# A change to a kernel

A Trainium2 kernel in raw Bass. Each change is traced through the code before it is run; then its result is given, and at the end why.

## The inputs

From the reference program:

~~~python
kernel_name = 'mk_sandwich_d1_jaxref_r8_5de0bf'
~~~

The reference program's inputs, by name, type and shape:

~~~text
L0_attn_x: float32 [4, 1024, 128]
L0_attn_ln_g: float32 [128]
L0_attn_ln_b: float32 [128]
L0_attn_wq: float32 [128, 1024]
L0_attn_bq: float32 [1024]
L0_attn_wk: float32 [128, 1024]
L0_attn_bk: float32 [1024]
L0_attn_wv: float32 [128, 1024]
L0_attn_bv: float32 [1024]
L0_attn_w0: float32 [1024, 128]
L0_attn_b0: float32 [128]
L0_ffn_router_w: float32 [8, 128]
L0_ffn_lora_down: float32 [8, 16, 128]
L0_ffn_lora_up: float32 [8, 128, 16]
~~~

## The kernel

This version passes the check below. Parts that the changes do not touch are left out, as marked.

~~~python
import concourse.bass as bass
from concourse import mybir
from contextlib import ExitStack
def sandwich_kernel(nc, x, ln_gb, w_pairs, qk_bias, bv, w0, b0, router_t, down_t, up_r, out, sums_dram):
    fp32, fp32r, bf16 = mybir.dt.float32, mybir.dt.float32r, mybir.dt.bfloat16
    ALU = mybir.AluOpType
    ACT = mybir.ActivationFunctionType
    AX = mybir.AxisListType
    P = 128
    T, E = x.shape
    B = 4
    S = T // B
    QB = S // P
    HD = w0.shape[0]
    D = 64
    PAIRS = HD // P
    N = B * PAIRS
    HALF = S // 2
    EXPERTS = router_t.shape[1]
    RANK = P // EXPERTS
    EPS = 1e-5
    SCALE = D ** -0.5
    MASKED = -1e30
    TILES = [[(0, 7, 512, 0)], [(0, 6, 512, 0)], [(0, 5, 512, 0)],
             [(0, 1, 256, 0)], [(0, 4, 512, 0)], [(0, 3, 512, 0)], [(0, 2, 384, 0), (0, 0, 128, 384)],
             [(1, 7, 512, 0)], [(1, 6, 384, 0), (1, 4, 128, 384)], [(1, 5, 256, 0)]]
    STEPS = len(TILES)
    T_STEPS = [range(0, 3), range(3, 7), range(7, 10)]
    BLOCKS = [[(0, 512, 512, 0, False)], [(0, 0, 512, 0, True)], [(1, 512, 512, 0, False)],
              [(1, 128, 384, 0, True), (3, 384, 128, 384, True)], [(2, 512, 512, 0, False)], [(3, 512, 512, 0, False)],
              [(2, 256, 256, 0, True), (6, 768, 256, 256, True)],
              [(4, 512, 512, 0, True)], [(5, 640, 384, 0, True), (7, 896, 128, 384, True)]]
    BLOCK_STEPS = len(BLOCKS)
    S_STEPS = [(1, range(3, 6)), (1, range(6, 9)), (2, range(0, 3))]
    ORDER = ["STSTTS", "STTSTTS", "STSTTS"]
    RING = 5
    FIRST = [0, 7]
    LAST = [6, 9]
    SUMMED = [s for s in range(STEPS) if s not in FIRST]
    LAST_SUMS = [(N - 1, 6), (N - 1, 8), (N - 1, 9)]
    def in_width(s):
        return sum(w for _, _, w, _ in TILES[s])
    def fills(t, g):
        found = []
        c, i = divmod(t, PAIRS) if t >= 0 else (0, -1)
        after, before = 1 <= c < B and t < N, 0 <= c < B - 1 and t >= 0
        x, y = ((1, 0), (1, 0), (0, 1))[g]
# ... lines 48 to 71 left out
    USE = {}
# ... lines 73 to 77 left out
            for use, bank in fills(t, g):
                USE[use] = (bank, count[bank])
                count[bank] += 1
    filled[N, 0] = dict(count)
    SPOT, BEFORE, holder = {}, {}, {}
    for t in range(-2, N):
        for g in range(3):
            ahead, blocks = S_STEPS[g]
            scores = [("S", t + ahead, s, h) for s in blocks for h in range(2) if 0 <= t + ahead < N]
            small = [use for use, bank in fills(t, g) if bank == "sc"]
            for user in small + scores if (t, g) == (-1, 2) else scores + small:
                SPOT[user] = len(SPOT) % 3
                BEFORE[user] = holder.get(SPOT[user])
                holder[SPOT[user]] = user
    def halves(n, s, h):
        return 2 * (BLOCK_STEPS * n + s) + h + 1
    ROOT_TIMES = [(1, 1, 0, 1), (2, 0, 2, 0), (3, 2, 1, 1), (4, 1, 3, 0), (7, 2, 4, 0)]
    ctx = ExitStack()
    with ctx:
        def sb(name, shape, dt=fp32):
            return ctx.enter_context(nc.sbuf_tensor(name, shape, dt))
        def ps(name, shape, dt=fp32):
            return ctx.enter_context(nc.psum_tensor(name, shape, dt))
        def sem(name):
            return ctx.enter_context(nc.semaphore(name))
        ident = sb("ident", [P, P])
        ident_bf = sb("ident_bf", [P, P], bf16)
        ident_half = sb("ident_half", [P, 2, P], bf16)
        mask_half = sb("mask_half", [P, 2, P], bf16)
        pick = sb("pick", [P, P], bf16)
        ones = sb("ones", [P, D])
        ln_col = sb("ln_col", [P, 2])
        b0_row = sb("b0_row", [P, E])
        bv_col = sb("bv_col", [P, PAIRS])
        router_sb = sb("router_sb", [P, EXPERTS])
        down_sb = sb("down_sb", [P, P])
        up_sb = sb("up_sb", [P, E])
        up_gated = sb("up_gated", [P, E])
        both_ways = sb("both_ways", [P, E])
        minus_half = sb("minus_half", [P, QB])
        earlier = sb("earlier", [P, EXPERTS, EXPERTS])
        own = sb("own", [P, EXPERTS])
        bias_col = sb("bias_col", [P, PAIRS, 2])
        w0_sb = sb("w0_sb", [P, PAIRS, E])
        wqk_high, wqk_low = (sb(f"wqk_{i}", [P, PAIRS, 2, P], fp32r) for i in ("high", "low"))
        wv_high, wv_low = (sb(f"wv_{i}", [P, PAIRS, P], fp32r) for i in ("high", "low"))
        x_high, x_low = (sb(f"x_{i}", [P, S], fp32r) for i in ("high", "low"))
        q_high, q_low, k_high, k_low = ([sb(f"{n}{i}", [P, S], fp32r) for i in range(3)]
                                        for n in ("q_high", "q_low", "k_high", "k_low"))
        v_sb = [sb(f"v_sb{i}", [P, QB, 2 * P]) for i in range(2)]
        ring = sb("ring", [P, RING, 2, HALF])
        total = sb("total", [P, 2, 2, 2, HALF])
        wt = ring[:].rearrange("p r h q -> p (r h q)")[:, 0:PAIRS * 3 * P].rearrange("p (a b) -> p a b", a=PAIRS)
        bv_wide = total[:, 1, 1].rearrange("p h q -> p (h q)").rearrange("p (a b) -> p a b", b=P)
        least = sb("least", [P, 2, 2 * QB])
        shift = sb("shift", [P, 2, 2, QB], bf16)
        shift_t = sb("shift_t", [32, P], bf16)
        shift_row = [sb(f"shift_row{i}", [P, S], bf16) for i in range(2)]
        sums_row = sb("sums_row", [P, HALF])
        sums = sb("sums", [P, 4, 4])
        inv_sums = sb("inv_sums", [P, 4, 4])
# ... lines 139 to 153 left out
        moments = [sb(f"moments{i}", [P, QB, 4]) for i in range(5)]
        sc = ps("sc", [P, 3, HALF])
        st = [ps(f"st{i}", [P, 2, HALF]) for i in range(2)]
        po = ps("po", [P, HALF])
        s_small, s_const, s_w_high, s_w_low = (sem(n) for n in ("s_small", "s_const", "s_w_high", "s_w_low"))
        s_w = [sem("s_w_first"), sem("s_w_rest")]
        s_x = [sem("s_x_first"), sem("s_x_second")]
# ... lines 161 to 183 left out
        SLOTS = range(-2, N)
        ROOTS = 4
        def reach(eng, semaphore, count):
            if count > 0:
                eng.wait_ge(semaphore, count)
        def at(*use):
            bank, _ = USE[use]
            return sc[:, SPOT[use], :] if bank == "sc" else st[bank][:].rearrange("p h q -> p (h q)")
        def wait_filled(eng, *use):
            bank, index = USE[use]
            eng.wait_ge(s_fill[bank], index + 1)
        def wait_taken(eng, *use):
            bank, index = USE[use]
            eng.wait_ge(s_free[bank], index + 1)
        def root_count(norm, c):
            order = ROOTS
            for b in range(B):
                for _, _, n, ahead in ROOT_TIMES:
                    of = b + 1 if ahead else b - 1
                    if 0 <= of < B and (n > 1 or of > 0):
                        order += 1
                        if (n, of) == (norm, c):
                            return order
        def tile_of(n, s):
            if s in FIRST:
                return total[:, FIRST.index(s), n % 2]
            return ring[:, ring_count(n, s) % RING]
        def ring_count(n, s):
            return n * len(SUMMED) + SUMMED.index(s)
        SUMS = sum(len(TILES[s]) for s in SUMMED)
        def sums_before(s):
            return sum(len(TILES[k]) for k in SUMMED if k < s)
        def half_of(s):
            return TILES[s][0][0]
        @block.sync
        def _(sp):
            flat = sums_dram.rearrange("h p i -> (h p i)").rearrange("(g q) -> g q", g=4)
            def load_x(dst, c, done):
                sp.dma_start(dst[:], x[bass.ds(c * S, S), :].rearrange("(t p) e -> p t e", p=P)).then_inc(done, 16)
            def load_weights(first, count):
                sp.dma_start(wt[:, first:first + count, :],
                             w_pairs[first:first + count, :, :].rearrange("a p n -> p a n")).then_inc(s_w[first > 0], 16)
            def move_shift(n):
                if n < 2:
                    sp.wait_ge(s_zero, 1)
                wait_taken(sp, "m", n, 0)
                reach(sp, s_st, STEPS * (n - 1))
                for h in range(2):
                    sp.dma_start(shift_row[n % 2][h * D:h * D + 2, :], shift_t[h * 16:h * 16 + 16, :]
                                 ).then_inc(s_shift_row, 16)
            def gather_sums(n):
                wait_taken(sp, "sum", n, 0)
                reach(sp, s_inv, n)
                for g in range(4):
                    sp.dma_start(sums[:, g, :], sums_row[32 * g:32 * g + 1, :].rearrange("o (p i) -> o p i", i=4)
                                 ).then_inc(s_sums, 16)
            def spread_sums(n):
                sp.wait_ge(s_inv, n + 1)
                reach(sp, s_inv_row, 32 * n)
                sp.dma_start(flat.rearrange("g (p i) -> p g i", p=P), inv_sums[:]).then_inc(s_inv_out, 16)
                sp.wait_ge(s_inv_out, 16 * (n + 1))
                reach(sp, s_norm, n)
                for h in range(2):
                    sp.dma_start(inv_row[h * D:(h + 1) * D, :].rearrange("d (a q) -> d a q", a=2),
                                 flat.rearrange("(a h) q -> h a q", h=2)[h:h + 1].to_broadcast([D, 2, HALF])
                                 ).then_inc(s_inv_row, 16)
            for half in range(2):
                sp.dma_start(x_a[:, 4 * half:4 * half + 4, :],
                             x[bass.ds(half * HALF, HALF), :].rearrange("(t p) e -> p t e", p=P)).then_inc(s_x[half], 16)
            for dst, src in ((ln_col[:], ln_gb), (bias_col[:], qk_bias.rearrange("a p n -> p a n"))):
                sp.dma_start(dst, src).then_inc(s_cols, 16)
# ... lines 255 to 260 left out
            sp.dma_start(bv_col[:], bv.rearrange("o (a p) -> p (o a)", p=P),
                         allow_slow_non_contiguous=True).then_inc(s_small, 16)
            for t in SLOTS:
                c, i = divmod(t, PAIRS) if t >= 0 else (0, -1)
                if t >= 1:
                    gather_sums(t - 1)
                    spread_sums(t - 1)
                if 0 <= t < N:
# ... lines 269 to 273 left out
                        load_x(x_b, c - 1, s_xb)
                    if t == 0:
                        sp.wait_ge(s_xt, 1)
                        load_x(x_a, 1, s_xa)
                    if i == 6 and c < B - 1:
                        wait_filled(sp, "z", c + 1, 0)
                        load_x(x_a, min(c + 2, B - 1), s_xa)
                if -1 <= t < N - 1:
                    move_shift(t + 1)
            sp.wait_ge(s_res, B - 1)
            sp.dma_start(out[(B - 2) * S:(B - 1) * S, :].rearrange("(t p) e -> p t e", p=P), res_b[:]).then_inc(s_out, 16)
            for a in range(2):
                sp.wait_ge(s_last, a + 1)
                sp.dma_start(out[bass.ds((B - 1) * S + a * HALF, HALF), :].rearrange("(t p) e -> p t e", p=P),
                             y_a[:, 4 * a:4 * a + 4, :]).then_inc(s_out, 16)
            sp.wait_ge(s_out, 16 * (B + 1))
        @block.gpsimd
        def _(pool):
            nc.gpsimd.memset(minus_half[:], -0.5)
            nc.gpsimd.memset(ident[:], 0.0)
            nc.gpsimd.memset(ident_bf[:], 0.0)
            nc.gpsimd.memset(ones[:], 1.0).then_inc(s_const, 1)
            pool.wait_ge(s_const, 1)
            nc.gpsimd.affine_select(out=ident[:], in_=ident[:], compare_op=ALU.not_equal, fill=1.0, base=0,
                                    pattern=[[-1, P]], channel_multiplier=1)
            nc.gpsimd.affine_select(out=ident_bf[:], in_=ident_bf[:], compare_op=ALU.not_equal, fill=1.0, base=0,
                                    pattern=[[-1, P]], channel_multiplier=1).then_inc(s_const, 1)
            nc.gpsimd.memset(ident_half[:], 0.0)
            nc.gpsimd.memset(mask_half[:], 0.0)
            nc.gpsimd.memset(pick[:], 0.0)
            nc.gpsimd.memset(earlier[:], 1.0)
            nc.gpsimd.memset(own[:], 1.0).then_inc(s_const, 1)
            pool_links = [0]
            def pool_link(ins):
                pool_links[0] += 1
                ins.then_inc(s_pool_link, 1)
                pool.wait_ge(s_pool_link, pool_links[0])
            def roots_of(norm, count, part=slice(0, QB)):
                mean, variance, root, moved = (moments[norm][:, part, a:a + 1].rearrange("p t o -> p (t o)") for a in range(4))
                pool.wait_ge(s_var, count)
                pool_link(nc.gpsimd.tensor_tensor(root, variance, minus_half[:, part], ALU.pow))
                nc.gpsimd.tensor_tensor(moved, mean, root, ALU.mult).then_inc(s_root, 1)
            def shifts(n):
                pool.wait_ge(s_least, n + 1)
                if n:
                    wait_filled(pool, "m", n - 1, 0)
                pool_link(nc.gpsimd.tensor_copy(shift[:, :, 0, :], least[:, :, QB:]))
                nc.gpsimd.tensor_tensor(shift[:, :, 1, :], least[:, :, QB:], shift[:, :, 0, :], ALU.subtract).then_inc(s_shift, 1)
            def start_acc(c):
                pool.wait_ge(s_ya, c + 1)
                wait_taken(pool, "c0", 0, 0)
                reach(pool, s_r, c - 1)
                nc.gpsimd.tensor_tensor(acc[c % 2][:], y_a[:], b0_row[:].unsqueeze(1).to_broadcast([P, QB, E]),
                                        ALU.add).then_inc(s_y, 1)
            def add_res(c):
                pool.wait_ge(s_n3, c + 1)
                nc.gpsimd.tensor_tensor(res_b[:], res_b[:], x_b[:], ALU.add).then_inc(s_res, 1)
            def add(n, s):
                half = half_of(s)
                pool.wait_ge(s_exp, STEPS * n + s + 1)
                pool.wait_ge(s_pv, STEPS * n + FIRST[half] + 1)
                for k, (_, _, w, col) in enumerate(TILES[s]):
                    reach(pool, s_add, SUMS * n + sums_before(s) + k)
                    so_far = total[:, half, n % 2, :, 0:w]
                    nc.gpsimd.tensor_tensor(so_far, so_far, tile_of(n, s)[:, :, col:col + w], ALU.add).then_inc(s_add, 1)
            def normalise(n):
                pool.wait_ge(s_inv_row, 32 * (n + 1))
                pool.wait_ge(s_o, 2 * n + 2)
                if n:
                    wait_filled(pool, "out", n - 1, 0)
                nc.gpsimd.tensor_tensor(o_norm[:], o_raw[n % 2][:], inv_row[:], ALU.mult).then_inc(s_norm, 1)
            def low_w(part, pairs):
                pool.wait_ge(s_w_high, part + 1)
                nc.gpsimd.tensor_tensor(wqk_low[:, pairs], wt[:, pairs, 0:2 * P].rearrange("p a (b c) -> p a b c", b=2),
                                        wqk_high[:, pairs].bitcast(fp32), ALU.subtract)
                nc.gpsimd.tensor_tensor(wv_low[:, pairs], wt[:, pairs, 2 * P:],
                                        wv_high[:, pairs].bitcast(fp32), ALU.subtract).then_inc(s_w_low, 1)
            def gate_constants():
                nc.gpsimd.affine_select(out=earlier[:], in_=earlier[:], compare_op=ALU.is_ge, fill=0.0, base=-1,
                                        pattern=[[1, EXPERTS], [-1, EXPERTS]], channel_multiplier=0)
                pool_link(nc.gpsimd.affine_select(out=own[:], in_=own[:], compare_op=ALU.is_ge, fill=0.0, base=0,
                                                  pattern=[[-RANK, EXPERTS]], channel_multiplier=1))
                nc.gpsimd.affine_select(out=own[:], in_=own[:], compare_op=ALU.is_ge, fill=0.0, base=RANK - 1,
                                        pattern=[[RANK, EXPERTS]], channel_multiplier=-1).then_inc(s_const, 1)
            def halves_of_masks():
                pool.wait_ge(s_const, 3)
                for h in range(2):
                    rows = slice(h * D, (h + 1) * D)
                    for a in range(2):
                        nc.gpsimd.affine_select(out=ident_half[rows, a, :], in_=ident_half[rows, a, :],
                                                compare_op=ALU.not_equal, fill=1.0, base=a * D, pattern=[[-1, P]],
                                                channel_multiplier=1)
                        nc.gpsimd.affine_select(out=mask_half[rows, a, :], in_=mask_half[rows, a, :],
                                                compare_op=ALU.is_ge, fill=MASKED, base=-a * D, pattern=[[1, P]],
                                                channel_multiplier=-1)
                    last = nc.gpsimd.affine_select(out=pick[rows, :], in_=pick[rows, :], compare_op=ALU.is_gt, fill=1.0,
                                                   base=-1, pattern=[[0, P]], channel_multiplier=1)
                    if h == 0:
                        pool_link(last)
                last.then_inc(s_const, 1)
                pool.wait_ge(s_const, 4)
            for count, (norm, part) in enumerate(((0, slice(0, 4)), (0, slice(4, 8)), (1, slice(0, 4)), (1, slice(4, 8)))):
                roots_of(norm, count + 1, part)
                if count == 1:
                    low_w(0, slice(0, 2))
            halves_of_masks()
            low_w(1, slice(2, 8))
            gate_constants()
            pool.wait_ge(s_small, 16 * 6)
            nc.gpsimd.tensor_copy(bv_wide, bv_col[:].unsqueeze(2).to_broadcast([P, PAIRS, P])).then_inc(s_bvw, 1)
            for t in SLOTS:
                c, i = divmod(t, PAIRS) if t >= 0 else (0, -1)
                after, before = 1 <= c < B and t < N, 0 <= c < B - 1 and t >= 0
                for g in range(3):
                    for slot, stretch, norm, ahead in ROOT_TIMES:
                        if (slot, stretch) == (i, g) and (before if ahead else after):
                            roots_of(norm, root_count(norm, c + 1 if ahead else c - 1))
                    if (t, g) == (0, 1):
                        start_acc(0)
                    if (i, g) == (0, 2) and c >= 2:
                        add_res(c - 2)
                    if (i, g) == (3, 1) and after:
                        pool.wait_ge(s_xb, 16 * c)
                        pool.wait_ge(s_r, c)
                        nc.gpsimd.tensor_tensor(x_b[:], x_b[:], res_b[:], ALU.add).then_inc(s_x1, 1)
                    if (i, g) == (5, 1) and before:
                        start_acc(c + 1)
                    for s in T_STEPS[g]:
                        if 0 <= t < N and s in SUMMED and (t, s) not in LAST_SUMS:
                            add(t, s)
                        if s == 4 and -1 <= t < N - 1:
                            shifts(t + 1)
# ... lines 406 to 408 left out
            for norm in range(2, 5):
# ... lines 410 to 412 left out
                if norm == 3:
                    add_res(B - 2)
        @block.tensor
        def _(pe):
            made = {}
            def need(semaphore, count):
                if count > made.get(semaphore, 0):
                    made[semaphore] = count
                    pe.wait_ge(semaphore, count)
            def need_taken(*use):
                bank, index = USE[use]
                need(s_free[bank], index + 1)
            def next_use(use):
                bank, index = USE[use]
                need(s_free[bank], index)
                if bank == "sc":
                    next_spot(use)
            def next_spot(user):
                held = BEFORE[user]
                if held is not None and held[0] == "S":
                    need(s_max, halves(*held[1:]))
                elif held is not None:
                    need_taken(*held)
            def turn_four(src, a, bank):
                for j in range(4):
                    last = nc.tensor.transpose(bank[:, j * P:(j + 1) * P], src[:, 4 * a + j, :], ident[:])
                return last
            def project(weight, n):
                b, p = divmod(n, PAIRS)
                if b:
                    need_taken("z", b, 0)
                need(s_w_low, 1 if p < 2 else 2)
                use = ("qk"[weight], n, 0)
                high, low = wqk_high[:, p, weight, :], wqk_low[:, p, weight, :]
                for c in range(2):
                    if not b:
                        need(s_xlow, c + 1)
                    dst, tokens = at(*use)[:, c * HALF:(c + 1) * HALF], slice(c * HALF, (c + 1) * HALF)
                    nc.tensor.matmul(dst, high, x_low[:, tokens], start=True, stop=False)
                    nc.tensor.matmul(dst, low, x_high[:, tokens], start=False, stop=False)
                    last = nc.tensor.matmul(dst, high, x_high[:, tokens], start=False, stop=True)
                return last
            def project_v(n, part):
                b, p = divmod(2 * n, PAIRS)
                if b:
                    need_taken("z", b, 0)
                else:
                    need(s_xlow, 2)
                need(s_w_low, 1 if p < 2 else 2)
                high, low = (w[:, p:p + 2, :].rearrange("p a c -> p (a c)") for w in (wv_high, wv_low))
                for a in range(4):
                    t = 4 * part + a
                    dst, tokens = at("v", n, part)[:, a * 2 * P:(a + 1) * 2 * P], slice(t * P, (t + 1) * P)
                    nc.tensor.matmul(dst, x_low[:, tokens], high, start=True, stop=False)
                    nc.tensor.matmul(dst, x_high[:, tokens], low, start=False, stop=False)
                    last = nc.tensor.matmul(dst, x_high[:, tokens], high, start=False, stop=True)
                return last
            def score(n, s):
                if s == 0:
                    need(s_high, 2 * n + 2)
                if n == 0:
                    need(s_const, 4)
                for h in range(2):
                    next_spot(("S", n, s, h))
                banks = [sc[:, SPOT["S", n, s, h], :] for h in range(2)]
                rows = [slice(h * D, (h + 1) * D) for h in range(2)]
                for i, k0, w, col, diagonal in BLOCKS[s]:
                    for h in range(2):
                        last = nc.tensor.matmul(banks[h][:, col:col + w], q_high[n % 3][rows[h], i * P:(i + 1) * P],
                                                k_high[n % 3][rows[h], k0:k0 + w], start=True, stop=not diagonal)
                    for a in range(2 * diagonal):
                        for h in range(2):
                            last = nc.tensor.matmul(banks[h][:, col:col + P], ident_half[rows[h], a, :],
                                                    mask_half[rows[h], a, :], start=False, stop=(a == 1))
                last.then_inc(s_score, 1)
            def score_t(n, s):
                half = half_of(s)
                if s == 0:
                    need_taken("k", n, 0)
                if s == 0:
                    need(s_shift_row, 32 * n + 32)
                need(s_exp, STEPS * n + s - 1)
                g = 0 if s < 3 else 1 if s < 7 else 2
                need(s_free[s % 2], filled[n, g][s % 2])
                rows = [slice(h * D, (h + 1) * D) for h in range(2)]
                b = n % 3
                pieces = []
                for _, j, w, col in TILES[s]:
                    pieces.append((slice(j * P, (j + 1) * P), slice(half * HALF, half * HALF + w), col, w, j // 4 == half))
                masked = [piece for piece in pieces if piece[4]]
                for i, (_, _, col, w, _) in enumerate(masked):
                    for a in range(2):
                        for h in range(2):
                            nc.tensor.matmul(st[s % 2][:, h, col + w - P:col + w], mask_half[rows[h], a, :],
                                             ident_half[rows[h], a, :], start=(i == 0 and a == 0), stop=False)
                spans = [(queries.stop - P, col + w - P, P) for _, queries, col, w, _ in masked]
                spans += [(queries.start, col, w - P * masks) for _, queries, col, w, masks in pieces if w > P * masks]
                for i, (q0, col, w) in enumerate(spans):
                    for h in range(2):
                        nc.tensor.matmul(st[s % 2][:, h, col:col + w], pick[rows[h], :],
                                         shift_row[n % 2][rows[h], q0:q0 + w], start=(i == 0 and not masked), stop=False)
                for i, (keys, queries, col, w, _) in enumerate(pieces):
                    for part, (k, q) in enumerate(((k_low[b], q_high[b]), (k_high[b], q_low[b]), (k_high[b], q_high[b]))):
                        for h in range(2):
                            last = nc.tensor.matmul(st[s % 2][:, h, col:col + w], k[rows[h], keys], q[rows[h], queries],
                                                    start=False, stop=(part == 2 and i + 1 == len(pieces)))
                last.then_inc(s_st, 1)
            def weigh(n, s):
# ... lines 521 to 524 left out
                if s == 0:
                    need_taken("v", n // 2, 1)
                for k, (_, j, w, col) in enumerate(TILES[s]):
                    for h in range(2):
                        c0 = (n % 2) * P + h * D
                        last = nc.tensor.matmul(po[h * D:(h + 1) * D, 0:w], v_sb[(n // 2) % 2][:, j, c0:c0 + D],
                                                tile_of(n, s)[:, h, col:col + w], start=(s in FIRST),
                                                stop=(s in LAST and k + 1 == len(TILES[s])))
                last.then_inc(s_pv, 1)
            def sum_up(n):
                need(s_add, SUMS * (n + 1))
                for half in range(2):
                    for h in range(2):
                        g = 2 * half + h
                        last = nc.tensor.matmul(at("sum", n, 0)[32 * g:32 * g + 32, :], ones[:, 0:32], total[:, half, n % 2, h, :],
                                                start=True, stop=True)
                return last
            def at_half(banks, t):
                return banks[:, t // 4, t % 4 * P:(t % 4 + 1) * P]
            def sum_last(half, steps):
                if half == 0:
                    need(s_max, 2 * BLOCK_STEPS * N)
                    need(s_add, SUMS * (N - 1) + sums_before(6))
                for s in steps:
                    need(s_exp, STEPS * (N - 1) + s + 1)
                    for k, (_, j, w, col) in enumerate(TILES[s]):
                        for h in range(2):
                            last = nc.tensor.matmul(sc[h * D:(h + 1) * D, half, 0:w], ones[:],
                                                    tile_of(N - 1, s)[:, h, col:col + w], start=(s in FIRST),
                                                    stop=(s in LAST and k + 1 == len(TILES[s])))
                last.then_inc(s_last_sum, 1)
            def turn_shift(n):
                need(s_shift, n + 1)
                return nc.tensor.transpose(at("m", n, 0).bitcast(bf16)[0:32, 0:P], shift[:].rearrange("p h s i -> p (h s i)"),
                                           ident_bf[:])
            def project_out(n):
                need(s_norm, n + 1)
                for t in range(QB):
                    last = nc.tensor.matmul(at("out", n, 0)[:, t * P:(t + 1) * P], o_norm[:, t * P:(t + 1) * P],
                                            w0_sb[:, n % PAIRS, :], start=True, stop=True)
                return last
            def project_up(a, bank):
                for j in range(4):
                    t = 4 * a + j
                    last = nc.tensor.matmul(bank[:, j * P:(j + 1) * P], u_t[:, t * P:(t + 1) * P], both_ways[:],
                                            start=True, stop=True)
                return last
            def fill(use, bank):
                kind, n, part = use
                next_use(use)
# ... lines 575 to 585 left out
                elif kind == "c0":
                    need(s_bvw, 1)
                    need(s_small, 16 * 6)
                    nc.tensor.transpose(dst[:, E:E + P], both_ways[:], ident[:])
                    for p in range(PAIRS):
                        last = nc.tensor.matmul(dst[:, 0:E], bv_wide[:, p, :], w0_sb[:, p, :], start=(p == 0),
                                                stop=(p == PAIRS - 1))
                elif kind == "z":
                    need(s_z, n + 1)
                    for a in range(2):
                        last = turn_four(z_a, a, dst[:, a * HALF:(a + 1) * HALF])
                elif kind == "u":
                    need(s_u, n + 1)
                    for a in range(2):
                        last = turn_four(u_b, a, dst[:, a * HALF:(a + 1) * HALF])
                elif kind == "logit":
                    need(s_first, n + 1)
                    last = nc.tensor.matmul(dst[:, 0:EXPERTS], first_tok[:], router_sb[:], start=True, stop=True)
                elif kind == "mix":
                    need(s_upg, n + 1)
                    last = nc.tensor.matmul(dst[:, 0:E], down_sb[:], up_gated[:], start=True, stop=True)
                elif kind == "up":
                    need_taken("u", n, 0)
                    need_taken("mix", n, 0)
                    for a in range(2):
                        last = project_up(a, dst[:, a * HALF:(a + 1) * HALF])
                last.then_inc(s_fill[bank], 1)
            need(s_const, 2)
            need(s_z0, 1)
            turn_four(z_a, 0, st[0][:, 0, :]).then_inc(s_zt, 1)
            need(s_z, 1)
            turn_four(z_a, 1, st[0][:, 1, :]).then_inc(s_xt, 1)
            for t in SLOTS:
                for g in range(3):
                    if (t, g) == (-1, 2):
                        fill(*fills(t, g)[0])
                    ahead, blocks = S_STEPS[g]
                    blocks, tiles = iter(blocks), iter(T_STEPS[g])
                    for kind in ORDER[g]:
                        s = next(blocks if kind == "S" else tiles)
                        if kind == "S" and 0 <= t + ahead < N:
                            score(t + ahead, s)
                        if kind == "T" and 0 <= t < N:
                            score_t(t, s)
                    for use, bank in fills(t, g)[(t, g) == (-1, 2):]:
                        if bank != "sc" and 0 <= t < N:
                            need(s_exp, STEPS * t + T_STEPS[g][-1] + (bank == T_STEPS[g][-1] % 2))
                        fill(use, bank)
                    if 0 <= t < N:
                        for s in T_STEPS[g]:
# ... lines 636 to 657 left out
            need(s_first, B)
            nc.tensor.matmul(sc[:, 0, 0:EXPERTS], first_tok[:], router_sb[:], start=True, stop=True).then_inc(s_last_logit, 1)
            need(s_upg, B)
            nc.tensor.matmul(sc[:, 2, 0:E], down_sb[:], up_gated[:], start=True, stop=True).then_inc(s_last_down, 1)
            need(s_ut_out, 2)
            need(s_dg, 1)
# ... lines 664 to 666 left out
        def _(act):
            act.wait_ge(s_const, 1)
            nc.scalar.activation(inv_sums[:, 0, 0:1], ones[:, 0:1], ACT.Exp)
            lines = [0]
            def take_z(src, tokens):
                lines[0] += 1
                nc.scalar.activation(src, src, ACT.Identity, bias=ln_col[:, 1:2], scale=ln_col[:, 0:1]).then_inc(s_zt_out, 1)
                act.wait_ge(s_zt_out, lines[0])
                nc.scalar.copy(x_high[:, tokens], src).then_inc(s_xhigh, 1)
            def norm_apply(norm, dst, src, tiles):
                m = moments[norm]
                for t in tiles:
                    last = nc.scalar.activation(dst[:, t, :], src[:, t, :], ACT.Identity, bias=m[:, t, 3:4],
                                                scale=m[:, t, 2:3])
                return last
            low, high = range(4), range(4, 8)
            def before_scores(b, place):
                if place == 6:
                    act.wait_ge(s_root, root_count(0, b))
                    act.wait_ge(s_y, b)
                    norm_apply(0, y_a, x_a, low)
                elif place == 7:
                    norm_apply(0, y_a, x_a, high).then_inc(s_ya, 1)
                elif place == 12:
                    act.wait_ge(s_root, root_count(1, b))
                    norm_apply(1, z_a, y_a, low)
                elif place == 13:
                    norm_apply(1, z_a, y_a, high).then_inc(s_z, 1)
# ... lines 695 to 711 left out
            def exponentials(n, s):
                w = in_width(s)
                act.wait_ge(s_st, STEPS * n + s + 1)
                if s in FIRST:
                    if n > 1:
                        wait_filled(act, "sum", n - 2, 0)
                    elif n == 1:
                        wait_taken(act, "c0", 0, 0)
                else:
                    r = ring_count(n, s) - RING
                    if r >= 0:
                        n0, k = divmod(r, len(SUMMED))
                        act.wait_ge(s_add, SUMS * n0 + sums_before(SUMMED[k]) + len(TILES[SUMMED[k]]))
                        act.wait_ge(s_pv, STEPS * n0 + SUMMED[k] + 1)
                    else:
                        act.wait_ge(s_w_low, 2)
                nc.scalar.activation(tile_of(n, s)[:, :, 0:w], st[s % 2][:, :, 0:w], ACT.Exp,
                                     scale=SCALE).then_inc(s_exp, 1)
            def take_o(n, half):
                act.wait_ge(s_pv, STEPS * n + LAST[half] + 1)
                reach(act, s_norm, n - 1)
                nc.scalar.copy(o_raw[n % 2][:, half * HALF:(half + 1) * HALF], po[:]).then_inc(s_o, 1)
            def spread_first():
                nc.scalar.copy(first_tok[:], u_t[:, 0:1].to_broadcast([P, P])).then_inc(s_first, 1)
            def exp_logits(c):
                act.wait_ge(s_lm, c + 1)
                nc.scalar.activation(gate[:, 2, :], gate[:, 0, :], ACT.Exp, bias=gate[:, 1, 0:1]).then_inc(s_ge, 1)
            def gate_up(c):
                if c == 0:
                    act.wait_ge(s_small, 16 * 6)
                act.wait_ge(s_gate, c + 1)
                nc.scalar.activation(up_gated[:], up_sb[:], ACT.Copy, scale=gate[:, 7, 0:1]).then_inc(s_upg, 1)
            def take(use, bank):
                kind, n, part = use
                if kind not in ("q", "k", "v", "m", "sum", "z", "u", "mix"):
                    return
                wait_filled(act, *use)
                src = at(*use)
                if kind in ("q", "k"):
                    dst, w = (q_high, 0) if kind == "q" else (k_high, 1)
                    reach(act, s_st, STEPS * (n - 2))
                    nc.scalar.activation(dst[n % 3][:], src, ACT.Identity,
# ... lines 754 to 783 left out
            act.wait_ge(s_zt, 1)
            take_z(st[0][:, 0, :], slice(0, HALF))
            act.wait_ge(s_xt, 1)
            take_z(st[0][:, 1, :], slice(HALF, S))
            for t in SLOTS:
                c, i = divmod(t, PAIRS) if t >= 0 else (0, -1)
                after = 1 <= c < B and t < N
                for g in range(3):
# ... lines 792 to 823 left out
            for a in range(2):
                act.wait_ge(s_last_turn, a + 1)
                nc.scalar.copy(u_t[:, a * HALF:(a + 1) * HALF], st[1][:, a, :]).then_inc(s_ut_out, 1)
                if a == 0:
                    act.wait_ge(s_ut_out, 1)
                    spread_first()
            exp_logits(b)
            gate_up(b)
            act.wait_ge(s_last_down, 1)
            nc.scalar.copy(both_ways[:], sc[:, 2, 0:E]).then_inc(s_dg, 1)
            for a, tiles in enumerate((low, high)):
                act.wait_ge(s_root, count + 5 + a)
                norm_apply(4, y_a, y_a, tiles).then_inc(s_last_f, 1)
        @block.vector
        def _(dve):
            links = [0]
            def link(ins):
                links[0] += 1
                ins.then_inc(s_link, 1)
                dve.wait_ge(s_link, links[0])
            def norm_stats(norm, src, tiles):
                m = moments[norm]
                for t in tiles:
                    last = nc.vector.bn_stats(stats[norm][:, t, :], src[:, t, :])
                link(last)
                for t in tiles:
                    last = nc.vector.bn_aggr(m[:, t, 0:2], stats[norm][:, t, :])
                link(last)
                mean, variance = (m[:, tiles[0]:tiles[-1] + 1, a:a + 1].rearrange("p t o -> p (t o)") for a in range(2))
                nc.vector.tensor_scalar(mean, mean, -1.0, None, ALU.mult)
                return nc.vector.tensor_scalar(variance, variance, EPS, None, ALU.add)
            def maxima(n, s):
                dve.wait_ge(s_score, BLOCK_STEPS * n + s + 1)
                if s == 0:
                    reach(dve, s_least, n)
                if s == 6:
                    reach(dve, s_shift, n)
                for h in range(2):
                    bank = sc[:, SPOT["S", n, s, h], :]
                    if s == 6:
                        last = nc.vector.tensor_reduce(least[:, h, 5:15:9], bank.rearrange("p (a k) -> p a k", a=2), AX.X,
                                                       ALU.max, negate=True)
                    else:
                        for i, k0, w, col, diagonal in BLOCKS[s]:
                            a = 2 * i + diagonal if i < 4 else i + 8
                            last = nc.vector.tensor_reduce(least[:, h, a:a + 1], bank[:, col:col + w], AX.X, ALU.max,
                                                           negate=True)
                    last.then_inc(s_max, 1)
            def least_of_two(n):
                dve.wait_ge(s_max, 2 * BLOCK_STEPS * (n + 1))
                reach(dve, s_shift, n)
                nc.vector.tensor_reduce(least[:, :, QB:QB + 4], least[:, :, 0:QB].rearrange("p h (i a) -> p h i a", a=2), AX.X,
                                        ALU.min).then_inc(s_least, 1)
            def take_logits(bank, free, count):
                nc.vector.tensor_copy(gate[:, 0, :], bank).then_inc(free, 1)
                dve.wait_ge(free, count)
                nc.vector.tensor_reduce(gate[:, 1, 0:1], gate[:, 0, :], AX.X, ALU.max, negate=True).then_inc(s_lm, 1)
            def rank_logits(b):
                if b == 0:
                    dve.wait_ge(s_const, 5)
                mine = gate[:, 0, :].unsqueeze(2).to_broadcast([P, EXPERTS, EXPERTS])
                others = gate[:, 0, :].unsqueeze(1).to_broadcast([P, EXPERTS, EXPERTS])
                nc.vector.tensor_tensor(rank8[:, 1], others, mine, ALU.is_gt)
                link(nc.vector.tensor_tensor(rank8[:, 0], others, mine, ALU.is_equal))
                link(nc.vector.tensor_tensor(rank8[:, 0], rank8[:, 0], earlier[:], ALU.mult))
                link(nc.vector.tensor_tensor(rank8[:, 0], rank8[:, 0], rank8[:, 1], ALU.add))
                link(nc.vector.tensor_reduce(gate[:, 3, :], rank8[:, 0], AX.X, ALU.add))
                link(nc.vector.tensor_scalar(gate[:, 3, :], gate[:, 3, :], 2.0, None, ALU.is_lt))
            def make_gate(c):
                dve.wait_ge(s_ge, c + 1)
                link(nc.vector.tensor_tensor(gate[:, 4, :], gate[:, 2, :], gate[:, 3, :], ALU.mult))
                link(nc.vector.tensor_tensor(gate[:, 5, :], gate[:, 4, :], own[:], ALU.mult))
                nc.vector.tensor_reduce(gate[:, 6, 1:2], gate[:, 5, :], AX.X, ALU.add)
                link(nc.vector.tensor_reduce(gate[:, 6, 0:1], gate[:, 4, :], AX.X, ALU.add))
                link(nc.vector.reciprocal(gate[:, 6, 2:3], gate[:, 6, 0:1]))
                nc.vector.tensor_tensor(gate[:, 7, 0:1], gate[:, 6, 1:2], gate[:, 6, 2:3], ALU.mult).then_inc(s_gate, 1)
            def take_up(a, bank):
                f = u_b[:, 4 * a:4 * a + 4, :]
                return nc.vector.tensor_tensor(f, bank.rearrange("p (j e) -> p j e", e=E), f, ALU.add)
            def take(use, bank):
                kind, n, part = use
                if kind not in ("q", "k", "out", "logit", "up", "c0", "z"):
                    return
                src = at(*use)
                if kind in ("q", "k"):
                    high, low, w = (q_high, q_low, 0) if kind == "q" else (k_high, k_low, 1)
                    dve.wait_ge(s_high, 2 * n + w + 1)
                    nc.vector.scalar_tensor_tensor(out=low[n % 3][:], in0=src, scalar=bias_col[:, n % PAIRS, w:w + 1],
                                                   in1=high[n % 3][:].bitcast(fp32), op0=ALU.add,
                                                   op1=ALU.subtract).then_inc(s_free[bank], 1)
                    return
# ... lines 915 to 919 left out
                if kind == "out":
# ... lines 921 to 923 left out
                    a = acc[n // PAIRS % 2][:]
                    nc.vector.tensor_tensor(a, src.rearrange("p (j e) -> p j e", e=E), a, ALU.add).then_inc(s_free[bank], 1)
                elif kind == "c0":
                    dve.wait_ge(s_small, 16 * 6)
                    nc.vector.tensor_copy(down_sb[:], src[:, E:E + P])
                    nc.vector.tensor_tensor(b0_row[:], src[:, 0:E], b0_row[:], ALU.add).then_inc(s_free[bank], 1)
                elif kind == "logit":
                    take_logits(src[:, 0:EXPERTS], s_free[bank], USE[use][1] + 1)
                elif kind == "up":
                    for a in range(2):
                        last = take_up(a, src[:, a * HALF:(a + 1) * HALF])
                    last.then_inc(s_free[bank], 1)
            def high_w(pairs, count):
                dve.wait_ge(s_w[count], 16)
                nc.vector.tensor_copy(wqk_high[:, pairs], wt[:, pairs, 0:2 * P].rearrange("p a (b c) -> p a b c", b=2))
                nc.vector.tensor_copy(wv_high[:, pairs], wt[:, pairs, 2 * P:]).then_inc(s_w_high, 1)
# ... lines 940 to 958 left out
            def before_scores(b, place):
                if place == 2:
                    dve.wait_ge(s_xa, 16 * b)
                    norm_stats(0, x_a, low)
                elif place == 3:
                    norm_stats(0, x_a, high).then_inc(s_var, 1)
                elif place == 9:
                    dve.wait_ge(s_ya, b + 1)
                    norm_stats(1, y_a, low)
                elif place == 10:
                    norm_stats(1, y_a, high).then_inc(s_var, 1)
# ... lines 970 to 988 left out
            for t in SLOTS:
                c, i = divmod(t, PAIRS) if t >= 0 else (0, -1)
                for g in range(3):
                    ahead, blocks = S_STEPS[g]
# ... lines 993 to 1012 left out
            mine = o_raw[(N - 1) % 2]
            for a, src in enumerate((mine[:, 0:HALF], po[:])):
                half = slice(a * HALF, (a + 1) * HALF)
                dve.wait_ge(s_last_sum, a + 1)
# ... lines 1017 to 1041 left out
            for a in range(2):
                dve.wait_ge(s_last_f, a + 1)
                rows = slice(4 * a, 4 * a + 4)
                nc.vector.tensor_tensor(y_a[:, rows, :], y_a[:, rows, :], x_a[:, rows, :], ALU.add).then_inc(s_last, 1)
def kernel(**inputs):
    import numpy as np
# ... lines 1048 to 1050 left out
    def a(name):
        return np.asarray(inputs[name])
    x = a("L0_attn_x")
    pairs = a("L0_attn_wq").shape[1] // 128
    def by_pair(w):
        return w.reshape(w.shape[0], pairs, 128).transpose(1, 0, 2)
# ... lines 1057 to 1072 left out
    args = {n: nc.dram_tensor(n, v.shape, mb.dt.from_np(v.dtype), kind="ExternalInput").ap() for n, v in arrays.items()}
    out = nc.dram_tensor("out", arrays["x"].shape, f32, kind="ExternalOutput").ap()
    sums = nc.dram_tensor("sums_dram", (2, 128, 8), f32).ap()
# ... lines 1076 to 1079 left out
~~~

## The check

Each version is built for the chip and then run in the instruction-level simulator with its race detector on. The run must end, and the outputs must be finite and agree with the reference within bounds. A version can fail by a data race, a semaphore race, a deadlock, NaN or inf, wrong values, a read of memory that it has not written, or a refusal by the build. The simulator fills memory that was never written with NaN and refuses most reads of bytes that still belong to an earlier tile.

## Change 1, to the kernel above

~~~diff
--- before.py
+++ after.py
@@ -105,6 +105,7 @@
         ident_half = sb("ident_half", [P, 2, P], bf16)
         mask_half = sb("mask_half", [P, 2, P], bf16)
         pick = sb("pick", [P, P], bf16)
+        key_mask = sb("key_mask", [P, HALF], bf16)
         ones = sb("ones", [P, D])
         ln_col = sb("ln_col", [P, 2])
         b0_row = sb("b0_row", [P, E])
@@ -301,6 +302,7 @@
             nc.gpsimd.memset(ident_half[:], 0.0)
             nc.gpsimd.memset(mask_half[:], 0.0)
             nc.gpsimd.memset(pick[:], 0.0)
+            nc.gpsimd.memset(key_mask[:], 0.0)
             nc.gpsimd.memset(earlier[:], 1.0)
             nc.gpsimd.memset(own[:], 1.0).then_inc(s_const, 1)
             pool_links = [0]
@@ -357,6 +359,8 @@
                                         pattern=[[RANK, EXPERTS]], channel_multiplier=-1).then_inc(s_const, 1)
             def halves_of_masks():
                 pool.wait_ge(s_const, 3)
+                nc.gpsimd.affine_select(out=key_mask[:, 0:P], in_=key_mask[:, 0:P], compare_op=ALU.is_ge, fill=MASKED, base=0,
+                                        pattern=[[1, P]], channel_multiplier=-1)
                 for h in range(2):
                     rows = slice(h * D, (h + 1) * D)
                     for a in range(2):
@@ -479,11 +483,7 @@
                 for i, k0, w, col, diagonal in BLOCKS[s]:
                     for h in range(2):
                         last = nc.tensor.matmul(banks[h][:, col:col + w], q_high[n % 3][rows[h], i * P:(i + 1) * P],
-                                                k_high[n % 3][rows[h], k0:k0 + w], start=True, stop=not diagonal)
-                    for a in range(2 * diagonal):
-                        for h in range(2):
-                            last = nc.tensor.matmul(banks[h][:, col:col + P], ident_half[rows[h], a, :],
-                                                    mask_half[rows[h], a, :], start=False, stop=(a == 1))
+                                                k_high[n % 3][rows[h], k0:k0 + w], start=True, stop=True)
                 last.then_inc(s_score, 1)
             def score_t(n, s):
                 half = half_of(s)
@@ -854,18 +854,20 @@
                 return nc.vector.tensor_scalar(variance, variance, EPS, None, ALU.add)
             def maxima(n, s):
                 dve.wait_ge(s_score, BLOCK_STEPS * n + s + 1)
+                if (n, s) == (0, 0):
+                    dve.wait_ge(s_const, 4)
                 if s == 0:
                     reach(dve, s_least, n)
                 if s == 6:
                     reach(dve, s_shift, n)
                 for h in range(2):
                     bank = sc[:, SPOT["S", n, s, h], :]
-                    if s == 6:
-                        last = nc.vector.tensor_reduce(least[:, h, 5:15:9], bank.rearrange("p (a k) -> p a k", a=2), AX.X,
-                                                       ALU.max, negate=True)
-                    else:
-                        for i, k0, w, col, diagonal in BLOCKS[s]:
-                            a = 2 * i + diagonal if i < 4 else i + 8
+                    for i, k0, w, col, diagonal in BLOCKS[s]:
+                        a = 2 * i + diagonal if i < 4 else i + 8
+                        if diagonal:
+                            last = nc.vector.tensor_tensor_reduce(bank[:, col:col + w], bank[:, col:col + w], key_mask[:, 0:w], -1.0, 3e38,
+                                                                  ALU.add, ALU.min, least[:, h, a:a + 1])
+                        else:
                             last = nc.vector.tensor_reduce(least[:, h, a:a + 1], bank[:, col:col + w], AX.X, ALU.max,
                                                            negate=True)
                     last.then_inc(s_max, 1)
~~~

### Trace

1. The diff, hunk by hunk.
 - Allocation: a new SBUF tensor `key_mask` of [128, 512] bf16, 1024 bytes per partition.
 - gpsimd: a memset of `key_mask` to 0.0 between the `pick` and `earlier` memsets.
 - gpsimd, `halves_of_masks`: an `affine_select` on `key_mask[:, 0:P]`, after the wait for `s_const` 3.
 - tensor, `score`: the bf16 mask matmuls into the `sc` banks go, and every score matmul is now `start=True, stop=True`.
 - vector, `maxima`: a wait for `s_const` 4 at (0, 0). The merged reduction for s == 6 goes. Diagonal blocks use `tensor_tensor_reduce`, which writes the bank in place and puts its result in `least[:, h, a:a + 1]`.

2. Is the new mask the same triangle as the old one? In the old form, for row p of a half, `ident_half[p, a, m]` is 1 where a*64 + p - m = 0, so m = p + 64a. `mask_half[p, a, j]` is MASKED where j - p - 64a < 0. The product summed over a is MASKED at (m, j) where j < m, each half giving all 128 output rows. In the new form the select keeps 0.0 where j - partition >= 0 and fills MASKED where j < partition. Row 0 masks nothing, row 64 masks keys 0..63, row 127 masks keys 0..126. The two triangles are equal.

3. Does it land at the right columns? The old matmuls wrote `banks[h][:, col:col + P]`. The new instruction pairs `bank[:, col:col + w]` with `key_mask[:, 0:w]`, so mask column 0 meets bank column `col`. For s=1, (0, 0, 512, 0): the triangle is at 0..127 and zeros follow up to 511. For s=3, (3, 384, 128, 384): bank 384..511 meets mask 0..127. For s=8, (5, 640, 384, 0) uses mask 0..383, and (7, 896, 128, 384) uses 0..127. The largest w is 512, the width of `key_mask`. Each diagonal block has k0 = i*128, so the triangle's origin is right.

4. Who writes those 512 columns before the first read? The memset covers all of them. `own`'s memset, later on the same queue, raises `s_const` to 3, and `pool.wait_ge(s_const, 3)` precedes the select, so the select reads finished zeros. The select precedes the `pool_link` wait taken at h == 0 and the `last.then_inc(s_const, 1)` that makes 4. The link's wait makes the pool stop behind work issued after the select. Each Q7 core handles its own partitions in instruction order, and completion joins all eight cores. DVE waits for `s_const` 4 before its first `maxima`, so the fill and the zeros are both visible.

5. Could that wait close a cycle? `s_const` 4 needs the four `roots_of`, which need `s_var` up to 4, and `low_w(0)`, which needs `s_w_high` 1. The first `maxima` also waits `s_score` 1, whose matmuls sit behind PE's `need(s_const, 4)`. DVE therefore already depended on 4 at this point, and no edge is new. Only the pool raises `s_const`, by one each time, so the threshold is met by one definite increment.

6. Arithmetic: operands are out, in0, in1, scale -1.0, initial value 3e38, `ALU.add`, `ALU.min`, accumulator. Read in that order, each element becomes -(score + mask), and the minimum of those is -max(score + mask), the quantity the old `ALU.max, negate=True` gave. Masked entries become about +1e30, below 3e38 and finite; the diagonal key j = m is never masked, so the minimum is an ordinary score. The Trainium skill does not give this builder's argument order; the printed values fit this reading and no other sensible one.

7. Are all columns of `least` still written once? Blocks with i < 4 give a = 2i + diagonal: i=0 gives 0 and 1, i=1 gives 2 and 3, i=2 gives 4 and 5, i=3 gives 6 and 7. Blocks 4..7 give 12..15. The removed slice `5:15:9` named 5 and 14; the loop for s=6 gives 5 for (2, ..., True) and 14 for i=6. `least_of_two` takes pairs of 0..7 into 8..11, unchanged.

8. Do the waits guarding `least` survive? Columns 0..7 of unit n are rewritten after `reach(dve, s_least, n)`. Columns 12..15 are first written at s=6, after `reach(dve, s_shift, n)`, which follows the pool's two reads in `shifts(n - 1)`. Both lines remain ahead of the loop.

9. DVE now writes PSUM, which it did not do on this path. Can PE meet that write? PE's write comes first: `last.then_inc(s_score, 1)` is on the last matmul, matmuls complete in program order, and DVE waits BLOCK_STEPS*n + s + 1. The next user of the spot runs `need(s_max, halves(...))`. For (0, 0, 0) that is 1, for (0, 0, 1) it is 2, for (31, 8, 1) it is 576 with N = 32. There is still one increment per half, on the last instruction of a strict FIFO engine, so the count of 2*9 per unit holds. In s=3, 6 and 8 the two in-place operations cover disjoint columns, 0..383 and 384..511 or 0..255 and 256..511, so neither reads the other's output.

10. PSUM bits: the second block of a bank starts with `start=True` and clears the bank's bits, but the first block's group is already closed and its data stays. DVE writes do not change the bits; the next holder's groups that are printed begin with `start=True` or are transposes. No later reader wants the raw scores: `score_t` recomputes them in `st`, with its own mask matmuls from `mask_half`, which is still built. The hidden parts of `fill` are covered by the same `next_spot`.

11. Legality: output and in0 are fp32 in PSUM, in1 is bf16 in SBUF, and the accumulator is fp32 [128, 1] in SBUF. There is one PSUM tensor input, as allowed, and a 4-byte PSUM write. With only one SBUF tensor input, the cross-quadrant hang does not arise. The in-place access has identical patterns, and a PSUM operand rules out the two-port modes.

12. Space: the printed tensors, with E = 128 and 8 pairs, sum to about 151,944 bytes per partition. The unprinted ones (lines 139 to 153) are named by use: about thirteen of 4096 bytes plus some 2.2 KB of small ones, giving roughly 207,400. Adding 1024 gives about 208,500 against about 212,800 usable. The hidden declarations stop an exact total, but this estimate leaves over 4 KB.

13. Weighing: no fault was found. The riskiest new access is the in-place DVE write into `sc`, ordered by `s_score` before it and by `need(s_max, halves(*held[1:]))` after it. Remaining doubt lies in the builder's reading of `tensor_tensor_reduce` and the unprinted allocations. The forecast is a pass.

Verdict before the run: it passes the check (chance of passing: 86 in 100).

### Result

The version passed the check. It also gave the right result on a Trainium2 chip.

## Why change 1 passed

A near version read memory that it had not written, or went out of bounds:

~~~text
RuntimeError: Attempt to read data for sbuf tensor key_mask (id: 11) accessed memory that's uninitialized
~~~

From that version to this one:

~~~diff
--- before.py
+++ after.py
@@ -107,5 +107,4 @@
         pick = sb("pick", [P, P], bf16)
         key_mask = sb("key_mask", [P, HALF], bf16)
-        unused = sb("unused", [P, HALF], bf16)
         ones = sb("ones", [P, D])
         ln_col = sb("ln_col", [P, 2])
@@ -304,4 +303,5 @@
             nc.gpsimd.memset(mask_half[:], 0.0)
             nc.gpsimd.memset(pick[:], 0.0)
+            nc.gpsimd.memset(key_mask[:], 0.0)
             nc.gpsimd.memset(earlier[:], 1.0)
             nc.gpsimd.memset(own[:], 1.0).then_inc(s_const, 1)
@@ -360,4 +360,6 @@
             def halves_of_masks():
                 pool.wait_ge(s_const, 3)
+                nc.gpsimd.affine_select(out=key_mask[:, 0:P], in_=key_mask[:, 0:P], compare_op=ALU.is_ge, fill=MASKED, base=0,
+                                        pattern=[[1, P]], channel_multiplier=-1)
                 for h in range(2):
                     rows = slice(h * D, (h + 1) * D)
@@ -853,4 +855,6 @@
             def maxima(n, s):
                 dve.wait_ge(s_score, BLOCK_STEPS * n + s + 1)
+                if (n, s) == (0, 0):
+                    dve.wait_ge(s_const, 4)
                 if s == 0:
                     reach(dve, s_least, n)
@@ -862,5 +866,5 @@
                         a = 2 * i + diagonal if i < 4 else i + 8
                         if diagonal:
-                            last = nc.vector.tensor_tensor_reduce(unused[:, 0:w], bank[:, col:col + w], key_mask[:, 0:w], -1.0, 3e38,
+                            last = nc.vector.tensor_tensor_reduce(bank[:, col:col + w], bank[:, col:col + w], key_mask[:, 0:w], -1.0, 3e38,
                                                                   ALU.add, ALU.min, least[:, h, a:a + 1])
                         else:
~~~

The version could most easily break at the new operand `key_mask`, which DVE reads in every diagonal block, up to its full 512 columns at s=1. Only two pool lines write it. `nc.gpsimd.memset(key_mask[:], 0.0)` covers all 512 columns, and the `affine_select` in `halves_of_masks` puts MASKED where the key lies before the row in columns 0..127.

The near version lacked both lines, and the simulator named the result: tensor `key_mask` "accessed memory that's uninitialized". Its DVE instruction already had `key_mask[:, 0:w]` as an operand. The rule comes from the message: bytes must be written before DVE reads them.

Order is closed by the code. The select follows the wait for `s_const` 3, and `last.then_inc(s_const, 1)` comes later on the same queue. The Trainium skill's GPSIMD page has an instruction complete only when all eight cores are done. DVE takes `dve.wait_ge(s_const, 4)` before its first read. A version with the writes but without that wait was not run.

The in-place write into `sc` is held by `s_score` before it. After it, one `s_max` increment per half releases the spot through `need(s_max, halves(*held[1:]))`. The add and negated minimum give the same value as the removed mask matmuls with `ALU.max, negate=True`, and the chip result was right.

The trace in hindsight. Step 4 decided it: memset, select and the wait for `s_const` 4 all precede the first DVE read. Steps 2, 3 and 6 carry the values, and step 9 the bank order. The last count of 576 in step 9 and the printed sum of 151,944 bytes in step 12 both recount.

Step 6 guessed the argument order of `tensor_tensor_reduce`; the correct values bear it out. Step 12 estimated unprinted allocations; the build settles that they fit, and the near version ran with another 1024 bytes for `unused`. Step 10 leaned on hidden parts of `fill`, which the printed `next_use` covers for the spots.

To carry over. When a mask moves from matmuls into a new SBUF operand of the reduction, check that every column the widest block reads is written, and that the reading engine waits for a count that shows the last of those writes complete, as `last.then_inc(s_const, 1)` does here.
